# Sharing the low-half probability subtraction between GpSimd and the Vector engine, with one completion semaphore per engine

A Trainium2 kernel in raw Bass, reviewed for correctness before it was run.

## The reference

~~~python
import numpy as np
import jax
import jax.numpy as jnp
def _softmax(x, axis=-1):
    return jax.nn.softmax(x, axis=axis)
def _gelu(x):
    return jax.nn.gelu(x, approximate=True)
def _silu(x):
    return jax.nn.silu(x)
def _sigmoid(x):
    return jax.nn.sigmoid(x)
def _layernorm(x, axis=-1, eps=1e-05):
    m = jnp.mean(x, axis=axis, keepdims=True)
    v = jnp.var(x, axis=axis, keepdims=True)
    return (x - m) / jnp.sqrt(v + eps)
def _scatter_add(tgt, idx, src, axis=0):
    return tgt.at[idx].add(src)
def _segment_sum(src, seg, n):
    return jax.ops.segment_sum(src, seg, n)
kernel_name = 'mk_seq_preln_d1_jaxref_r8_21dd88'
def setup_inputs(seed: int=0):
    np.random.seed(seed)
    _w = jnp.asarray
    def _L0_attn_setup():
        import jax, jax.numpy as jnp
        import numpy as np
        import math
        D_MODEL, N_HEADS, D_K, D_C, D_HR = (128, 8, 128, 32, 32)
        B, S = (4, 256)
        key = jax.random.key(seed)
        ks = jax.random.split(key, 17)
        def lin(k, fan_in, fan_out):
            lim = 1.0 / math.sqrt(fan_in)
            kw, kb = jax.random.split(k)
            W = jax.random.uniform(kw, (fan_in, fan_out), jnp.float32, -lim, lim)
            b = jax.random.uniform(kb, (fan_out,), jnp.float32, -lim, lim)
            return (W, b)
        W_DQ, b_DQ = lin(ks[0], D_MODEL, D_C)
        W_UQ, b_UQ = lin(ks[1], D_C, N_HEADS * D_K)
        W_DKV, b_DKV = lin(ks[2], D_MODEL, D_C)
        W_UK, b_UK = lin(ks[3], D_C, N_HEADS * D_K)
        W_UV, b_UV = lin(ks[4], D_C, N_HEADS * D_K)
        W_QR, b_QR = lin(ks[5], D_C, N_HEADS * D_HR)
        W_KR, b_KR = lin(ks[6], D_MODEL, D_HR)
        W_O, b_O = lin(ks[7], N_HEADS * D_K, D_MODEL)
        h_t = jax.random.normal(ks[8], (B, S, D_MODEL), jnp.float32)
        return {'h_t': h_t, 'W_DQ': W_DQ, 'b_DQ': b_DQ, 'W_UQ': W_UQ, 'b_UQ': b_UQ, 'W_DKV': W_DKV, 'b_DKV': b_DKV, 'W_UK': W_UK, 'b_UK': b_UK, 'W_UV': W_UV, 'b_UV': b_UV, 'W_QR': W_QR, 'b_QR': b_QR, 'W_KR': W_KR, 'b_KR': b_KR, 'W_O': W_O, 'b_O': b_O}
    _L0_attn_in = _L0_attn_setup()
    def _L0_ffn_setup():
        import jax, jax.numpy as jnp
        import numpy as np
        BLOCK = 16
        _GRID = jnp.array([0.0, 0.5, 1.0, 1.5, 2.0, 3.0, 4.0, 6.0], dtype=jnp.float32)
        _MID = jnp.array([0.25, 0.75, 1.25, 1.75, 2.5, 3.5, 5.0], dtype=jnp.float32)
        def fp4_quant_dequant(x):
            shape = x.shape
            xb = x.reshape(shape[:-1] + (shape[-1] // BLOCK, BLOCK))
            scale = jnp.max(jnp.abs(xb), axis=-1, keepdims=True) / 6.0
            scale = jnp.maximum(scale, jnp.float32(1e-12))
            xn = xb / scale
            idx = jnp.searchsorted(_MID, jnp.abs(xn))
            q = _GRID[idx] * jnp.sign(xn) * scale
            return q.reshape(shape)
        def fp4_linear(x, w):
            xq = fp4_quant_dequant(x)
            wq = fp4_quant_dequant(w)
            return jnp.einsum('bsk,nk->bsn', xq, wq)
        key = jax.random.key(seed)
        k1, k2, k3, k4 = jax.random.split(key, 4)
        H, I = (128, 352)
        x = jax.random.normal(k1, (4, 512, H), dtype=jnp.float32)
        w_gate = jax.random.normal(k2, (I, H), dtype=jnp.float32) * 0.02
        w_up = jax.random.normal(k3, (I, H), dtype=jnp.float32) * 0.02
        w_down = jax.random.normal(k4, (H, I), dtype=jnp.float32) * 0.02
        return {'x': x, 'w_gate': w_gate, 'w_up': w_up, 'w_down': w_down}
    _L0_ffn_in = _L0_ffn_setup()
    _d = {'L0_attn_h_t': _L0_attn_in['h_t'], 'L0_attn_W_DQ': _L0_attn_in['W_DQ'], 'L0_attn_b_DQ': _L0_attn_in['b_DQ'], 'L0_attn_W_UQ': _L0_attn_in['W_UQ'], 'L0_attn_b_UQ': _L0_attn_in['b_UQ'], 'L0_attn_W_DKV': _L0_attn_in['W_DKV'], 'L0_attn_b_DKV': _L0_attn_in['b_DKV'], 'L0_attn_W_UK': _L0_attn_in['W_UK'], 'L0_attn_b_UK': _L0_attn_in['b_UK'], 'L0_attn_W_UV': _L0_attn_in['W_UV'], 'L0_attn_b_UV': _L0_attn_in['b_UV'], 'L0_attn_W_QR': _L0_attn_in['W_QR'], 'L0_attn_b_QR': _L0_attn_in['b_QR'], 'L0_attn_W_KR': _L0_attn_in['W_KR'], 'L0_attn_b_KR': _L0_attn_in['b_KR'], 'L0_attn_W_O': _L0_attn_in['W_O'], 'L0_attn_b_O': _L0_attn_in['b_O'], 'L0_ffn_w_gate': _L0_ffn_in['w_gate'], 'L0_ffn_w_up': _L0_ffn_in['w_up'], 'L0_ffn_w_down': _L0_ffn_in['w_down']}
    _x0 = _d['L0_attn_h_t']
    _d['L0_attn_h_t'] = jax.random.normal(jax.random.fold_in(jax.random.key(seed), 1), (8, 1024, 128), dtype=_x0.dtype)
    del _x0
    return _d
def reference(L0_attn_h_t, L0_attn_W_DQ, L0_attn_b_DQ, L0_attn_W_UQ, L0_attn_b_UQ, L0_attn_W_DKV, L0_attn_b_DKV, L0_attn_W_UK, L0_attn_b_UK, L0_attn_W_UV, L0_attn_b_UV, L0_attn_W_QR, L0_attn_b_QR, L0_attn_W_KR, L0_attn_b_KR, L0_attn_W_O, L0_attn_b_O, L0_ffn_w_gate, L0_ffn_w_up, L0_ffn_w_down):
    def _L0_attn_ref(h_t, W_DQ, b_DQ, W_UQ, b_UQ, W_DKV, b_DKV, W_UK, b_UK, W_UV, b_UV, W_QR, b_QR, W_KR, b_KR, W_O, b_O):
        import jax, jax.numpy as jnp
        import numpy as np
        import math
        D_MODEL, N_HEADS, D_K, D_C, D_HR = (128, 8, 128, 32, 32)
        B, S = (4, 256)
        b, s, _ = h_t.shape
        c_q = h_t @ W_DQ + b_DQ
        c_kv = h_t @ W_DKV + b_DKV
        q_c = (c_q @ W_UQ + b_UQ).reshape(b, s, N_HEADS, D_K).transpose(0, 2, 1, 3)
        k_c = (c_kv @ W_UK + b_UK).reshape(b, s, N_HEADS, D_K).transpose(0, 2, 1, 3)
        v_c = (c_kv @ W_UV + b_UV).reshape(b, s, N_HEADS, D_K).transpose(0, 2, 1, 3)
        q_r = (c_q @ W_QR + b_QR).reshape(b, s, N_HEADS, D_HR).transpose(0, 2, 1, 3)
        k_r = (h_t @ W_KR + b_KR)[:, None, :, :]
        k_r = jnp.broadcast_to(k_r, (b, N_HEADS, s, D_HR))
        q = jnp.concatenate([q_c, q_r], axis=-1)
        k = jnp.concatenate([k_c, k_r], axis=-1)
        scale = 1.0 / math.sqrt(D_K + D_HR)
        scores = jnp.einsum('bhsd,bhtd->bhst', q, k) * scale
        attn = jax.nn.softmax(scores, axis=-1)
        o = jnp.einsum('bhst,bhtd->bhsd', attn, v_c)
        o = o.transpose(0, 2, 1, 3).reshape(b, s, N_HEADS * D_K)
        return o @ W_O + b_O
    def _L0_ffn_ref(x, w_gate, w_up, w_down):
        import jax, jax.numpy as jnp
        import numpy as np
        BLOCK = 16
        _GRID = jnp.array([0.0, 0.5, 1.0, 1.5, 2.0, 3.0, 4.0, 6.0], dtype=jnp.float32)
        _MID = jnp.array([0.25, 0.75, 1.25, 1.75, 2.5, 3.5, 5.0], dtype=jnp.float32)
        def fp4_quant_dequant(x):
            shape = x.shape
            xb = x.reshape(shape[:-1] + (shape[-1] // BLOCK, BLOCK))
            scale = jnp.max(jnp.abs(xb), axis=-1, keepdims=True) / 6.0
            scale = jnp.maximum(scale, jnp.float32(1e-12))
            xn = xb / scale
            idx = jnp.searchsorted(_MID, jnp.abs(xn))
            q = _GRID[idx] * jnp.sign(xn) * scale
            return q.reshape(shape)
        def fp4_linear(x, w):
            xq = fp4_quant_dequant(x)
            wq = fp4_quant_dequant(w)
            return jnp.einsum('bsk,nk->bsn', xq, wq)
        gate = fp4_linear(x, w_gate)
        y = fp4_linear(x, w_up)
        h = jax.nn.silu(gate) * y
        return fp4_linear(h, w_down)
    x = L0_attn_h_t
    x = x + _L0_attn_ref(_layernorm(x, axis=-1), L0_attn_W_DQ, L0_attn_b_DQ, L0_attn_W_UQ, L0_attn_b_UQ, L0_attn_W_DKV, L0_attn_b_DKV, L0_attn_W_UK, L0_attn_b_UK, L0_attn_W_UV, L0_attn_b_UV, L0_attn_W_QR, L0_attn_b_QR, L0_attn_W_KR, L0_attn_b_KR, L0_attn_W_O, L0_attn_b_O)
    x = x + _L0_ffn_ref(_layernorm(x, axis=-1), L0_ffn_w_gate, L0_ffn_w_up, L0_ffn_w_down)
    return x
_drawn_inputs = setup_inputs
def setup_inputs(seed=0):
    import zlib
    import numpy as np
    out = dict(_drawn_inputs(seed))
    spreads = {}
    factors = {'L0_attn_W_DQ': 8.0,
     'L0_attn_b_DQ': 8.0,
     'L0_attn_W_UQ': 8.0,
     'L0_attn_b_UQ': 8.0,
     'L0_attn_W_DKV': 8.0,
     'L0_attn_b_DKV': 4.212,
     'L0_attn_W_UK': 8.0,
     'L0_attn_b_UK': 8.0,
     'L0_attn_W_UV': 3.285,
     'L0_attn_W_QR': 8.0,
     'L0_attn_b_QR': 8.0,
     'L0_attn_W_KR': 8.0,
     'L0_attn_b_KR': 8.0,
     'L0_attn_b_O': 2.979,
     'L0_ffn_w_gate': 5.741,
     'L0_ffn_w_up': 5.637,
     'L0_ffn_w_down': 5.66}
    for name, (base, spread) in spreads.items():
        noise = np.random.default_rng([zlib.crc32(name.encode()), seed]).standard_normal(out[name].shape)
        drawn = base * np.exp(spread * noise) if base else spread * noise
        out[name] = jnp.asarray(drawn.astype(out[name].dtype))
    for name, factor in factors.items():
        out[name] = (out[name] * factor).astype(out[name].dtype)
    return out
~~~

## The kernel before

This version passed the check below.

Parts that the change does not touch are left out, as marked.

~~~python
from contextlib import ExitStack
import concourse.bass as bass
from concourse import mybir
F32 = mybir.dt.float32
F32R = mybir.dt.float32r
BF16 = mybir.dt.bfloat16
F16 = mybir.dt.float16
U32 = mybir.dt.uint32
ALU = mybir.AluOpType
ACT = mybir.ActivationFunctionType
AX = mybir.AxisListType
P = 128
LN_EPS = 1e-5
FP4_BLOCK = 16
FP4_MAX = 6.0
FP4_MIN_SCALE = 1e-12
EXPONENT_BITS = 0x7F800000
ROUND_HALF = 1.5 * 2.0 ** 22
TIES_DOWN = 1.0 - 2.0 ** -24
class Chain:
    def __init__(self, sem, per_pass):
        self.sem, self.per_pass = sem, per_pass
# ... lines 23 to 37 left out
def mla_fp4_ffn_kernel(nc, x, W_DQ, b_DQ, W_UQ, b_UQ, W_DKV, b_DKV, W_UK, b_UK, W_UV, b_UV,
                       W_QR, b_QR, W_KR, b_KR, W_O, b_O, w_gate, w_up, w_down, out):
    B, S, D = x.shape
    DC = W_DQ.shape[1]
    DR = W_KR.shape[1]
    H = W_QR.shape[1] // DR
    DK = W_UQ.shape[1] // H
    I = w_gate.shape[0]
    LAT = DC + DR
    NT = S // P
    HALF = 512
    NSTEP = 2 * NT
    CW = 3 * DC + 1
    SCALE = float(DK + DR) ** -0.5
    NRING = 8
    RUSES = NSTEP // NRING
    LAG = 4
    QK = 3 * DC + 2
    IK = [(k, min(P, I - k)) for k in range(0, I, P)]
    NIK = len(IK)
    NB_H = I // FP4_BLOCK
    NX2 = 4
    PLEAD = NSTEP + 7
    NQ = 4
    assert 2 * LAT == P and D == P and DK == P and NT * P == S and H == NT
    with ExitStack() as ctx:
        def sb(name, shape, dt=F32):
            return ctx.enter_context(nc.sbuf_tensor(name, shape, dt))
        def bank(name):
            return ctx.enter_context(nc.psum_tensor(name, [P, HALF], F32))
        def sem(name):
            return ctx.enter_context(nc.semaphore(name))
        scores_ps = [bank(f"scores_ps{i}") for i in range(2)]
        rowmax_ps = [bank(f"rowmax_ps{i}") for i in range(2)]
        values_ps = [bank(f"values_ps{i}") for i in range(2)]
        miscA, miscB = bank("miscA"), bank("miscB")
        misc = [miscA, miscB]
        q_bank = [miscB, miscA]
        STEADY = (miscB, miscB, miscB, values_ps[1], miscB, miscB, miscA)
        piece_bank = [miscB, values_ps[0]]
        lead_bank = rowmax_ps + values_ps
        TAIL = (rowmax_ps[0], rowmax_ps[1], scores_ps[0], miscB, miscA, scores_ps[1], values_ps[0])
        ident = sb("ident", [P, P])
        ones_row = sb("ones_row", [1, P])
        minus_half = sb("minus_half", [P, NT])
# ... lines 83 to 128 left out
        shift_lo = sb("shift_lo", [NT, P], F32R)
        prob = sb("prob", [P, NRING, HALF])
        prob_lo = sb("prob_lo", [P, NRING, HALF], F16)
        prob_hi = prob[:, :, :].bitcast(BF16).rearrange("p r (n two) -> p r n two", two=2)[:, :, :, 1]
        ctx_sum = sb("ctx_sum", [P, 2, 4, DC])
        row_sum_inv = sb("row_sum_inv", [P, 2, 4])
# ... lines 135 to 152 left out
        quant_h = [sb(f"quant_h{i}", [P, n]) for i, n in enumerate((NB_H,) * 3 + (I, I))]
        x_loaded = sem("x_loaded")
        down_w_loaded, up_w_loaded, ffn_w_loaded = sem("down_w_loaded"), sem("up_w_loaded"), sem("ffn_w_loaded")
        res_loaded = [sem(f"res_loaded{i}") for i in range(2)]
        out_stored = [sem(f"out_stored{i}") for i in range(2)]
        consts_ready, ident_zeroed = sem("consts_ready"), sem("ident_zeroed")
        setup_pe, setup_act, absorb_ready = sem("setup_pe"), sem("setup_act"), sem("absorb_ready")
        chain_s = Chain(sem("chain_s"), 9 * (2 * NIK + 1))
        var_ready, rstd_ready = sem("var_ready"), sem("rstd_ready")
        minus_mean_ready, xn_ready = sem("minus_mean_ready"), sem("xn_ready")
        xn_transposed, xn_t_ready = sem("xn_transposed"), sem("xn_t_ready")
        k_projected, k_hi_ready, k_lo_ready = sem("k_projected"), sem("k_hi_ready"), sem("k_lo_ready")
        cq_projected, cq_hi_ready, cq_ready = sem("cq_projected"), sem("cq_hi_ready"), sem("cq_ready")
        c_projected, c_ready = sem("c_projected"), sem("c_ready")
        chain_ln, chain_c = Chain(sem("chain_ln"), 4), Chain(sem("chain_c"), 4)
        q_projected, q_hi_ready = sem("q_projected"), sem("q_hi_ready")
        q_rest, q_lo_ready = sem("q_rest"), sem("q_lo_ready")
        probe_ready, probe_reduced = sem("probe_ready"), sem("probe_reduced")
        max_ready, max_transposed = sem("max_ready"), sem("max_transposed")
        shift_ready, shift_loaded = sem("shift_ready"), sem("shift_loaded")
        scores_ready, prob_ready, prob_lo_ready = sem("scores_ready"), sem("prob_ready"), sem("prob_lo_ready")
        prob_used = [sem(f"prob_used{i}") for i in range(NRING)]
        values_used = [sem(f"values_used{i}") for i in range(2)]
        chain_h = Chain(sem("chain_h"), 2)
        ctx_transposed, ctx_t_ready = sem("ctx_transposed"), sem("ctx_t_ready")
        attn_out, x2_ready = sem("attn_out"), sem("x2_ready")
        var2_ready, rstd2_ready = sem("var2_ready"), sem("rstd2_ready")
        xq_ready, xq_transposed, xq_t_ready = sem("xq_ready"), sem("xq_transposed"), sem("xq_t_ready")
        gate_up, tanh_ready, gated_ready = sem("gate_up"), sem("tanh_ready"), sem("gated_ready")
        hidden_ready, hq_ready = sem("hidden_ready"), sem("hq_ready")
        hq_transposed, hq_t_ready = sem("hq_transposed"), sem("hq_t_ready")
        down, y_ready = sem("down"), sem("y_ready")
        chain_x, chain_h2 = Chain(sem("chain_x"), 11), Chain(sem("chain_h2"), 8)
        N_DOWN_W, N_UP_W, N_FFN_W = 10, 10, 5
        W_TURNED = 3 * DC + 2
        def cols(half):
            return slice(half * HALF, (half + 1) * HALF)
        class Quantizer:
            def __init__(self, chain, temps, src, dst):
                rows, n = src.shape
                self.chain, self.src, self.dst = chain, self.blocks(src), self.blocks(dst)
                self.max, self.scale, self.inv = (t[:rows, :n // FP4_BLOCK] for t in temps[:3])
                self.a, self.b = (t[:rows, :n] for t in temps[3:])
            def blocks(self, t):
                return t.rearrange("p (n k) -> p n k", k=FP4_BLOCK)
            def spread(self, t):
                return t.unsqueeze(2).to_broadcast([t.shape[0], t.shape[1], FP4_BLOCK])
            def largest(self):
                self.chain.wait()
# ... lines 202 to 212 left out
                self.chain.wait()
                self.chain.mark(nc.vector.tensor_scalar(self.b.bitcast(U32), self.a.bitcast(U32), EXPONENT_BITS, None,
                                                        ALU.bitwise_and))
            def steps(self):
                self.chain.wait()
                self.chain.mark(nc.vector.tensor_scalar(self.b, self.b, 1.0, ROUND_HALF, ALU.max, ALU.mult))
            def add(self):
                self.chain.wait()
                self.chain.mark(nc.vector.scalar_tensor_tensor(out=self.a, in0=self.a, scalar=TIES_DOWN, in1=self.b,
                                                               op0=ALU.mult, op1=ALU.add))
            def subtract(self):
                self.chain.wait()
                self.chain.mark(nc.vector.tensor_tensor(self.a, self.a, self.b, ALU.subtract))
            def store(self):
                self.chain.wait()
                return nc.vector.tensor_tensor(self.dst, self.blocks(self.a), self.spread(self.scale), ALU.mult)
        def tile_of(b, h, stage):
            back = stage - 1
            bb, j = (b - 1, h - back) if h >= back else (b - 2, h - back + NT)
            return bb, j, b * H + h - NT - back
        def in_stage(b, h, stage):
            return not isinstance(b, int) or b * H + h - NT - (stage - 1) >= 0
        def all_batches(eng, batch):
            batch(0, 0)
            batch(1, 1)
            with eng.Fori(1, B // 2 - 1) as p:
                batch(2 * p, 0)
                batch(2 * p + 1, 1)
            batch(B - 2, 0)
            batch(B - 1, 1)
        block = ctx.enter_context(nc.Block())
        @block.sync
        def _(sp):
            def row(v):
                return v.rearrange("(a n) -> a n", a=1)
            def column(v):
                return v.rearrange("(p a) -> p a", a=1)
            def again(w, times):
                return w.unsqueeze(0).to_broadcast([times] + list(w.shape))
            loads = []
            def load(signal, dst, src):
# ... lines 254 to 298 left out
            def batch(b, par):
                last = isinstance(b, int) and b == B - 1
                for h in range(H):
                    if in_stage(b, h, 1):
                        load_residual(*tile_of(b, h, 1))
                    if h == 3 and not (isinstance(b, int) and b + 2 >= B):
                        load_x(b + 2)
                    if not (last and h == H - 1):
# ... lines 307 to 320 left out
            for r in range(2):
                sp.wait_ge(out_stored[r], 16 * (B * NT // 2 + 1))
        @block.gpsimd
        def _(pool):
            pool.memset(ident[:, :], 0.0).then_inc(ident_zeroed, 1)
            pool.wait_ge(ident_zeroed, 1)
            pool.affine_select(out=ident[:, :], in_=ident[:, :], compare_op=ALU.not_equal, fill=1.0, base=0,
                               pattern=[[-1, P]], channel_multiplier=1).then_inc(consts_ready, 1)
            def inverse_std(b):
                pool.wait_ge(var_ready, b + 1)
                pool.tensor_tensor(rstd[:, :], var_eps[:, :], minus_half[:, :], ALU.pow).then_inc(rstd_ready, 1)
            def inverse_std2(i):
                pool.wait_ge(var2_ready, i + 1)
                pool.tensor_tensor(rstd2[:, :], var_eps2[:, :], minus_half[:, 0:1], ALU.pow).then_inc(rstd2_ready, 1)
            def batch(b, par):
                last = isinstance(b, int) and b == B - 1
                for h in range(H):
                    n = b * H + h
                    for u in range(NSTEP):
                        r = u % NRING
                        pool.wait_ge(prob_ready, NSTEP * n + u + 1)
                        pool.tensor_tensor(prob_lo[:, r, :], prob[:, r, :], prob_hi[:, r, :], ALU.subtract)\
                            .then_inc(prob_lo_ready, 1)
                        if u == 6 and in_stage(b, h, 1):
                            inverse_std2(n - NT)
                        if u == 10 and h == 0 and not last:
                            inverse_std(b + 1)
            pool.wait_ge(consts_ready, 11)
            inverse_std(0)
            all_batches(pool, batch)
            for j in range(NT):
                inverse_std2((B - 1) * NT + j)
        @block.scalar
        def _(act):
            W3 = 3 * DC
            def normalize_x(b, j):
                if j == 0:
                    act.wait_ge(minus_mean_ready, b + 1)
                ins = nc.scalar.activation(xn[:, j, :], x_in[:, j, :], ACT.Identity, bias=minus_mean[:, j:j + 1],
                                           scale=rstd[:, j:j + 1])
                if j % (NT // 2) == NT // 2 - 1:
                    ins.then_inc(xn_ready, 1)
            def copy_xn_t(b, half, src):
# ... lines 364 to 394 left out
            def copy_ffn_weights(g):
                act.wait_ge(setup_pe, 6 + g)
                if g < 2:
                    nc.scalar.copy(wgu_t[:, g, :], miscB[:, 0:I]).then_inc(setup_act, 1)
                else:
                    for t, (k, m) in enumerate(IK):
                        ins = nc.scalar.copy(wdown_t[0:m, t, :], miscB[0:m, t * P:(t + 1) * P])
                    ins.then_inc(setup_act, 1)
            def batch(b, par):
                last = isinstance(b, int) and b == B - 1
                for h in range(H):
                    n = b * H + h
                    i = n - NT
                    nxt = 1 - par
                    for u in range(NSTEP):
                        r = u % NRING
                        act.wait_ge(scores_ready, NSTEP * n + u + 1)
                        act.wait_ge(prob_used[r], RUSES * n + u // NRING + 1)
                        nc.scalar.activation(prob[:, r, :], scores_ps[u % 2][:, :], ACT.Exp).then_inc(prob_ready, 1)
                        if not (last and h + 2 >= H):
                            if u in (0, 2):
# ... lines 416 to 418 left out
                        if u == 0 and not last:
                            if h == 4:
                                keys_high(b + 1, nxt, 1, piece_bank[1])
                            if h == 5:
                                cq_high(b + 1, nxt, 1, piece_bank[1])
                        if u == 2 and in_stage(b, h, 1):
                            copy_context_t(i, STEADY[0])
                        if u == 6 and in_stage(b, h, 2):
                            tanh(i - 1, STEADY[3])
                        if u in (4, 6, 8) and isinstance(b, int) and b == 0 and h == H - 1:
                            copy_ffn_weights(u // 2 - 2)
                        if u in (7, 8, 9, 10) and h in (1, 2) and not last:
# ... lines 431 to 433 left out
                        if u == 12 and not last:
                            if h in (1, 2):
                                copy_xn_t(b + 1, h - 1, piece_bank[0])
                            if h == 3:
                                keys_high(b + 1, nxt, 0, piece_bank[0])
                            if h == 4:
                                cq_high(b + 1, nxt, 0, piece_bank[0])
                        if u == 15 and in_stage(b, h, 1):
                            copy_xq_t(i, STEADY[2])
# ... lines 443 to 496 left out
        def _(dve):
            for half in range(2):
                nc.vector.memset(row_sum_inv[:, half, :], 1.0).then_inc(values_used[half], 1)
            for r in range(NRING):
                nc.vector.memset(prob_lo[:, r, 0:1], 0.0).then_inc(prob_used[r], 1)
            nc.vector.memset(ones_row[:, :], 1.0).then_inc(consts_ready, 1)
            nc.vector.memset(minus_half[:, :], -0.5).then_inc(consts_ready, 1)
# ... lines 504 to 515 left out
            def statistics(b):
# ... lines 517 to 520 left out
                nc.vector.tensor_tensor(total, stats[:, :, 1], stats[:, :, 4], ALU.add)
                nc.vector.tensor_tensor(diff, stats[:, :, 1], stats[:, :, 4], ALU.subtract)
                chain_ln.link(nc.vector.tensor_tensor(squares, stats[:, :, 2], stats[:, :, 5], ALU.add))
                nc.vector.tensor_scalar(mean[:, :], total, 0.5, None, ALU.mult)
# ... lines 525 to 533 left out
            def keys_low(b, par, half, src):
                dve.wait_ge(k_hi_ready, 6 * b + 3 * half + 1)
                nc.vector.scalar_tensor_tensor(out=keys[par][LAT:P, cols(half)], in0=src[LAT:P, :],
                                               scalar=bias_k[LAT:P, 0:1], in1=k_hi2[LAT:P, cols(half)],
                                               op0=ALU.add, op1=ALU.subtract).then_inc(k_lo_ready, 1)
            def cq_low(b, par, half, src):
                dve.wait_ge(cq_hi_ready, 2 * b + half + 1)
                rows = slice(DC, 2 * DC)
                nc.vector.scalar_tensor_tensor(out=cq[par][rows, cols(half)], in0=src[rows, :],
                                               scalar=bias_q[rows, 0:1], in1=cq[par][rows, cols(half)],
                                               op0=ALU.add, op1=ALU.subtract).then_inc(cq_ready, 1)
            def split_values(b, par, src):
                chain_c.begin(dve, b)
                dve.wait_ge(c_projected, b + 1)
                cp = src[:, 0:NT * DC].rearrange("p (j d) -> p j d", d=DC)
                chain_c.link(nc.vector.tensor_tensor(c_full[:, :, :], cp, bias_c[:, :].unsqueeze(1).to_broadcast([P, NT, DC]),
                                                     ALU.add))
                hi, mid, lo = (cval[par][:, :, (2 - k) * DC:(3 - k) * DC] for k in range(3))
                chain_c.link(nc.vector.tensor_copy(hi, c_full[:, :, :]))
                chain_c.link(nc.vector.tensor_tensor(c_rest[:, :, :], c_full[:, :, :], hi, ALU.subtract))
                chain_c.link(nc.vector.tensor_copy(mid, c_rest[:, :, :]))
                nc.vector.tensor_tensor(lo, c_rest[:, :, :], mid, ALU.subtract).then_inc(c_ready, 1)
                chain_c.end()
            def probe_max(n, h, k, src):
                dve.wait_ge(probe_ready, NSTEP * n + k + 1)
                nc.vector.tensor_reduce(tile_max[:, h % 2, k // 2, k % 2:k % 2 + 1], src[:, :], AX.X, ALU.max)\
                    .then_inc(probe_reduced, 1)
            def max_of_rows(n, h):
                dve.wait_ge(probe_reduced, NSTEP * (n + 1))
                nc.vector.tensor_reduce(row_max[:, :], tile_max[:, h % 2, :, :], AX.X, ALU.max).then_inc(max_ready, 1)
            def shift_high(n):
                dve.wait_ge(max_transposed, n + 1)
                nc.vector.tensor_scalar(shift_hi[:, :], miscA[0:NT, 0:P], -1.0, None, ALU.mult).then_inc(shift_ready, 1)
            def shift_low(n):
                dve.wait_ge(shift_ready, 2 * n + 1)
                nc.vector.scalar_tensor_tensor(out=shift_lo[:, :], in0=miscA[0:NT, 0:P], scalar=-1.0, in1=shift_hi[:, :],
                                               op0=ALU.mult, op1=ALU.subtract).then_inc(shift_ready, 1)
            def normalize(n, h, par, half):
                chain_h.begin(dve, n)
                chain_h.n = half
                dve.wait_ge(prob_used[NRING - 1], RUSES * n + (half + 1) * RUSES // 2 + 1)
                acc = values_ps[half][:, 0:4 * CW].rearrange("p (s c) -> p s c", c=CW)
                nc.vector.tensor_reduce(ctx_sum[:, half, :, :], acc[:, :, 0:3 * DC].rearrange("p s (k d) -> p s d k", k=3),
                                        AX.X, ALU.add)
                chain_h.link(nc.vector.reciprocal(row_sum_inv[:, half, :], acc[:, :, 3 * DC]))
                nc.vector.tensor_tensor(context[par][:, 4 * half:4 * half + 4, h * DC:(h + 1) * DC], ctx_sum[:, half, :, :],
                                        row_sum_inv[:, half, :].unsqueeze(2).to_broadcast([P, 4, DC]),
                                        ALU.mult).then_inc(values_used[half], 1)
# ... lines 582 to 594 left out
            def normalize_x2(j, i):
                dve.wait_ge(rstd2_ready, i + 1)
                chain_x.mark(nc.vector.tensor_scalar(x2n[:, :], x2[:, j % NX2, :], mean_var2[:, 0:1], rstd2[:, 0:1],
                                                     ALU.subtract, ALU.mult))
            def gate(i, gate_ps):
                dve.wait_ge(tanh_ready, i + 1)
# ... lines 601 to 610 left out
                hquant.largest()
            def add_out(b, j, i, src):
                dve.wait_ge(down, i + 1)
                dve.wait_ge(out_stored[j % 2], 16 * (b * (NT // 2) + j // 2 + 1))
                nc.vector.tensor_tensor(y[:, j % 2, :], src[:, 0:D], x2[:, j % NX2, :], ALU.add).then_inc(y_ready, 1)
            xquant = Quantizer(chain_x, quant_x, x2n[:, :], xq[:, :])
            hquant = Quantizer(chain_h2, quant_h, hidden[:, :], hq[:, :])
            def weight_quantizer(t):
                if t == 2 * NIK:
                    return Quantizer(chain_s, quant_h, wdown_raw[:, :], wq_down[:, :])
                rows = IK[t % NIK][1]
                return Quantizer(chain_s, quant_h, wraw[0:rows, t, :], wq_x[0:rows, t, :])
            def batch(b, par):
                last = isinstance(b, int) and b == B - 1
                for h in range(H):
                    n = b * H + h
                    i = n - NT
                    nxt = 1 - par
                    s1, s2, s3 = (in_stage(b, h, k) for k in (1, 2, 3))
                    def probe_step(u):
                        ahead, k = (u + PLEAD) // NSTEP, (u + PLEAD) % NSTEP
                        if not (last and h + ahead >= H):
                            probe_max(n + ahead, h + ahead, k, rowmax_ps[k % 2])
                    weights = isinstance(b, int) and b == 0 and h < 2 * NIK + 1
                    if weights:
                        wquant = weight_quantizer(h)
                        if h == 0:
                            dve.wait_ge(ffn_w_loaded, 16 * N_FFN_W)
                            chain_s.begin(dve, 0)
                    probe_step(0)
                    if h == 1 and not last:
                        minus_mean_scaled(b + 1)
                    if s3:
                        chain_h2.resume(dve, i - 2, 3)
                        hquant.divide()
                    probe_step(1)
                    if s3:
                        hquant.exponents()
                    if h == 0 and not last:
                        row_statistics(b + 1, 0)
                    if s3:
# ... lines 652 to 655 left out
                    if not last:
                        if h == 4:
                            keys_low(b + 1, nxt, 1, piece_bank[1])
                        if h == 5:
                            cq_low(b + 1, nxt, 1, piece_bank[1])
                    probe_step(3)
                    if s3:
                        hquant.subtract()
                    probe_step(4)
                    if not (isinstance(b, int) and b == 0 and h == 0):
                        normalize(n - 1, (h - 1) % H, par if h > 0 else nxt, 1)
                    probe_step(5)
                    if weights:
# ... lines 669 to 728 left out
                    if weights:
                        wquant.subtract()
                    if s1:
                        xquant.steps()
                    if s1:
                        xquant.add()
                    if s1:
                        xquant.subtract()
                    probe_step(13)
                    if weights:
# ... lines 739 to 742 left out
                    if not last:
                        if h == 3:
                            keys_low(b + 1, nxt, 0, piece_bank[0])
                        if h == 4:
                            cq_low(b + 1, nxt, 0, piece_bank[0])
                        if h == 5:
                            split_values(b + 1, nxt, piece_bank[0])
                    normalize(n, h, par, 0)
                    probe_step(14)
# ... lines 752 to 780 left out
            for k in range(PLEAD):
                probe_max(k // NSTEP, k // NSTEP, k % NSTEP, lead_bank[k % 4])
                if k == NSTEP - 1:
                    max_of_rows(0, 0)
                if k == NSTEP + 3:
                    shift_high(0)
                    shift_low(0)
# ... lines 788 to 797 left out
            for k in range(NT + 2):
# ... lines 799 to 813 left out
                if s1:
                    xquant.divide()
                hquant.subtract()
                if s1:
                    xquant.exponents()
# ... lines 819 to 828 left out
                if s1:
                    xquant.subtract()
                if s2:
                    largest_hidden(i - 1)
# ... lines 833 to 847 left out
        def _(pe):
# ... lines 849 to 880 left out
            def probe(n, h, k, par):
                if k == 0:
                    pe.wait_ge(q_hi_ready, 2 * (n + 1))
                    pe.wait_ge(q_lo_ready, 2 * (n + 1))
                pe.wait_ge(probe_reduced, NSTEP * n + k - 1)
                probe_product(h, k, par, rowmax_ps[k % 2])
            def probe_product(h, k, par, dst):
                j, half = k // 2, k % 2
                mm(dst[:, :], q_hi[h % NQ][:, j * P:(j + 1) * P], keys[par][:, cols(half)],
                   start=True, stop=True).then_inc(probe_ready, 1)
            def turn_max(n):
                pe.wait_ge(max_ready, n + 1)
                tr(miscA[0:NT, 0:P], row_max[:, :], ident[:, :]).then_inc(max_transposed, 1)
            def score(n, h, u, par):
                half, t = u // NT, u % NT
                if u == 0:
                    pe.wait_ge(shift_loaded, 32 * (n + 1))
                    pe.wait_ge(q_lo_ready, 2 * (n + 1))
                if not (isinstance(n, int) and n == 0 and u < 2):
                    pe.wait_ge(prob_ready, NSTEP * n + u - 1)
                to = scores_ps[u % 2]
                mm(to[:, :], keys[par][:, t * P:(t + 1) * P], q_hi[h % NQ][:, cols(half)], start=True, stop=False)
                mm(to[:, :], keys_one[par][:, t * P:(t + 1) * P], q_lo[h % NQ][:, cols(half)], start=False, stop=True)\
                    .then_inc(scores_ready, 1)
            def values(n, v, par):
                half, t, r = v // NT, v % NT, v % NRING
                if t == 0:
                    pe.wait_ge(values_used[half], n + 1)
                pe.wait_ge(prob_ready, NSTEP * n + v + 1)
                pe.wait_ge(prob_lo_ready, NSTEP * n + v + 1)
                for s in range(4):
                    blk = slice(s * P, (s + 1) * P)
                    mm(values_ps[half][:, s * CW:(s + 1) * CW], prob_hi[:, r, blk], cval[par][:, t, 0:CW],
                       start=(t == 0 and s == 0), stop=False, skip_group_check=True)
                    last = mm(values_ps[half][:, s * CW + DC:(s + 1) * CW], prob_lo[:, r, blk], cval[par][:, t, DC:CW],
                              start=False, stop=(t == NT - 1), skip_group_check=True)
                last.then_inc(prob_used[r], 1)
            def turn_context(b, j, par, dst):
                pe.wait_ge(values_used[j // 4], (b + 1) * H + 1)
                for k in range(2):
                    last = tr(dst[:, k * P:(k + 1) * P], context[par][:, j, k * P:(k + 1) * P], ident[:, :])
                last.then_inc(ctx_transposed, 1)
            def attention_out(i, dst, k):
                if k == 0:
                    pe.wait_ge(ctx_t_ready, i + 1)
                mm(dst[:, 0:D], context_t[:, k * P:(k + 1) * P], wvo[:, k, :], start=(k == 0), stop=False)
                if k == 0:
                    return
                mm(dst[:, 0:D], ones_row[:, :], bias_row[:, :], start=False, stop=True).then_inc(attn_out, 1)
            def turn_xq(i, dst):
# ... lines 931 to 948 left out
            def turn_ffn_weights(g):
                if g == 0:
                    pe.wait_ge(chain_s.sem, chain_s.per_pass)
                else:
                    pe.wait_ge(setup_act, 7 + g)
                for t, (k, m) in enumerate(IK):
                    if g < 2:
                        last = tr(miscB[:, k:k + m], wq_x[0:m, g * NIK + t, :], ident[0:m, 0:m])
                    else:
                        last = tr(miscB[0:m, t * P:(t + 1) * P], wq_down[:, k:k + m], ident[:, :])
                last.then_inc(setup_pe, 1)
            def batch(b, par):
                last = isinstance(b, int) and b == B - 1
                for h in range(H):
                    n = b * H + h
                    i = n - NT
                    nxt = 1 - par
                    s1, s2, s3 = (in_stage(b, h, k) for k in (1, 2, 3))
                    for u in range(NSTEP):
                        score(n, h, u, par)
                        ahead, k = (u + PLEAD) // NSTEP, (u + PLEAD) % NSTEP
                        if not (last and h + ahead >= H):
                            probe(n + ahead, (h + ahead) % H, k, par if h + ahead < H else nxt)
                        if not (last and h + 2 >= H):
                            if u == 0:
                                if in_stage(b, h - 1, 1):
                                    pe.wait_ge(xq_t_ready, i)
                                project_q((h + 2) % H, 0, par if h + 2 < H else nxt)
                        if u == 0 and not last and h in (4, 5):
                            pe.wait_ge(values_used[0], n + 1)
                            (project_keys if h == 4 else project_cq)(b + 1, 1, piece_bank[1])
                        if u == 2:
                            if in_stage(b, h, 4):
                                pe.wait_ge(y_ready, i - 2)
                            if not (last and h + 2 >= H):
                                project_q((h + 2) % H, 1, par if h + 2 < H else nxt)
                                pe.wait_ge(q_lo_ready, 2 * (n + 2) + 1)
                            elif s1:
                                pe.wait_ge(xq_t_ready, i)
                            if s1:
                                turn_context(b - 1, h, nxt, STEADY[0])
                        if u in (4, 6, 8) and isinstance(b, int) and b == 0 and h == H - 1:
                            turn_ffn_weights(u // 2 - 2)
                        if u == 4 and not last:
# ... lines 993 to 1012 left out
                        if u == 12:
                            if isinstance(b, int) and b == 0 and h == H - 1:
                                pe.wait_ge(setup_act, 10)
                            if s3:
# ... lines 1017 to 1032 left out
                        if u == 14:
                            if not (last and h + 1 >= H):
                                pe.wait_ge(shift_ready, 2 * (n + 2))
                            if s3:
                                down_out(i - 2, STEADY[6])
                        if u == 15:
                            if not last:
                                if h in (1, 2):
                                    pe.wait_ge(xn_t_ready, 2 * (b + 1) + h)
                                if h == 3:
                                    keys_read(b + 1, 0)
                                if h == 4:
                                    cq_read(b + 1, 0)
                                if h == 5:
                                    pe.wait_ge(c_ready, b + 2)
                            if s1:
                                turn_xq(i, STEADY[2])
                        if u % 2:
                            for v in (u - LAG - 1, u - LAG):
                                if v >= 0:
                                    values(n, v, par)
                                elif not (isinstance(b, int) and b == 0 and h == 0):
                                    values(n - 1, NSTEP + v, par if h > 0 else nxt)
                        if u in (1, 3) and not (last and h + 2 >= H):
                            subtract_high(n + 2, h + 2, u // 2)
            pe.wait_ge(consts_ready, 11)
            for half in range(2):
                transpose_xn(0, half, misc[half])
            pe.wait_ge(down_w_loaded, 16 * N_DOWN_W)
            for half in range(2):
                project_keys(0, half, misc[half])
            pe.wait_ge(up_w_loaded, 16 * N_UP_W)
            W = DC + 1
            for h in range(H):
                hc = slice(h * DK, (h + 1) * DK)
                dst, at = scores_ps[h // 4], h % 4 * W_TURNED
                tr(dst[:, at:at + W], wuq[:, hc], ident[0:W, 0:W])
                tr(dst[:, at + W:at + W + DC], wuk[:, hc], ident[0:DC, 0:DC])
                last = tr(dst[:, at + W + DC:at + 2 * W + DC], wuv[:, hc], ident[0:W, 0:W])
                if h % 4 == 3:
                    last.then_inc(setup_pe, 1)
            for half in range(2):
                keys_read(0, half)
# ... lines 1076 to 1096 left out
            mm(rowmax_ps[1][0:1, 0:D], ones_row[:, 0:1], bo_row[:, :], start=False, stop=True).then_inc(setup_pe, 1)
            for half in range(2):
                subtract_high(0, 0, half)
            for half in range(2):
                q_read(0, half)
                project_q(1, half, 0)
            for half in range(2):
                subtract_high(1, 1, half)
            pe.wait_ge(setup_act, 7)
            for k in range(PLEAD):
                if k >= 4:
                    pe.wait_ge(probe_reduced, k - 3)
                probe_product(k // NSTEP, k % NSTEP, 0, lead_bank[k % 4])
                if k == NSTEP + 2:
                    q_read(1, 1)
                    turn_max(0)
            q_read(1, 0)
            pe.wait_ge(c_ready, 1)
            all_batches(pe, batch)
            for u in range(LAG):
                values(B * H - 1, NSTEP - LAG + u, 1)
            pe.wait_ge(values_used[0], B * H + 1)
            turn_context(B - 1, 0, 1, TAIL[0])
            for k in range(2):
                attention_out((B - 1) * NT, TAIL[1], k)
            for k in range(NT + 2):
                i = (B - 1) * NT + k
                pe.wait_ge(y_ready, i - 2)
                if k < NT + 1:
                    pe.wait_ge(hidden_ready, i - 1)
                    gate_product(i - 1, TAIL[3])
                    up_product(i - 1, TAIL[4])
                if k + 1 < NT:
                    turn_context(B - 1, k + 1, 1, TAIL[0])
                    pe.wait_ge(x2_ready, i + 1)
                    for part in range(2):
                        attention_out(i + 1, TAIL[1], part)
                turn_hq(i - 2, TAIL[5])
                if k < NT:
                    turn_xq(i, TAIL[2])
                down_out(i - 2, TAIL[6])
_INS = ['h_t', 'W_DQ', 'b_DQ', 'W_UQ', 'b_UQ', 'W_DKV', 'b_DKV', 'W_UK', 'b_UK', 'W_UV', 'b_UV', 'W_QR', 'b_QR',
        'W_KR', 'b_KR', 'W_O', 'b_O']
_INS = [f'L0_attn_{n}' for n in _INS] + ['L0_ffn_w_gate', 'L0_ffn_w_up', 'L0_ffn_w_down']
_OUTS = [((8, 1024, 128), 'float32')]
def kernel(**inputs):
# ... lines 1143 to 1148 left out
    for name in _INS:
        a = _np.ascontiguousarray(inputs[name])
        arrays[f"in_{name}_dram"] = a
        args.append(nc.dram_tensor(f"in_{name}_dram", a.shape, _mybir.dt.from_np(a.dtype), kind="ExternalInput").ap())
    for i, (shape, dtype) in enumerate(_OUTS):
        dt = _mybir.dt.from_np(_np.dtype(dtype))
        args.append(nc.dram_tensor(f"out_{i}_dram", shape, dt, kind="ExternalOutput").ap())
    mla_fp4_ffn_kernel(nc, *args)
    r = _run(nc, [arrays], core_ids=[0])
    got = tuple(r.results[0][f"out_{i}_dram"] for i in range(len(_OUTS)))
    return got[0]
~~~

## The change

The subtraction that forms `prob_lo` from `prob` and `prob_hi` ran entirely on GpSimd. This version moves a static set of tiles per head to the Vector engine: three per head in the first batch, one per head in the steady state, and a denser set in the last head, where the Vector engine has no more row-maximum probes to reduce. The Vector engine does its share inside `probe_step`, three steps behind the scores. `prob_lo_ready` becomes `prob_lo_gpsimd` and `prob_lo_vector`, and the PE works out which one to await and at what count.

~~~diff
--- before.py
+++ after.py
@@ -58,8 +58,9 @@
     NB_H = I // FP4_BLOCK
     NX2 = 4
     PLEAD = NSTEP + 7
     NQ = 4
+    TILES, TILES_FIRST_BATCH, TILES_LAST_HEAD = (5,), (3, 7, 11), tuple(range(1, NSTEP - 2, 2))
     assert 2 * LAT == P and D == P and DK == P and NT * P == S and H == NT
     with ExitStack() as ctx:
         def sb(name, shape, dt=F32):
             return ctx.enter_context(nc.sbuf_tensor(name, shape, dt))
@@ -169,9 +170,10 @@
         q_rest, q_lo_ready = sem("q_rest"), sem("q_lo_ready")
         probe_ready, probe_reduced = sem("probe_ready"), sem("probe_reduced")
         max_ready, max_transposed = sem("max_ready"), sem("max_transposed")
         shift_ready, shift_loaded = sem("shift_ready"), sem("shift_loaded")
-        scores_ready, prob_ready, prob_lo_ready = sem("scores_ready"), sem("prob_ready"), sem("prob_lo_ready")
+        scores_ready, prob_ready = sem("scores_ready"), sem("prob_ready")
+        prob_lo_gpsimd, prob_lo_vector = sem("prob_lo_gpsimd"), sem("prob_lo_vector")
         prob_used = [sem(f"prob_used{i}") for i in range(NRING)]
         values_used = [sem(f"values_used{i}") for i in range(2)]
         chain_h = Chain(sem("chain_h"), 2)
         ctx_transposed, ctx_t_ready = sem("ctx_transposed"), sem("ctx_t_ready")
@@ -229,8 +231,18 @@
         def tile_of(b, h, stage):
             back = stage - 1
             bb, j = (b - 1, h - back) if h >= back else (b - 2, h - back + NT)
             return bb, j, b * H + h - NT - back
+        def vector_tiles(b, h):
+            if isinstance(b, int) and b == 0:
+                return TILES_FIRST_BATCH
+            if isinstance(b, int) and b == B - 1 and h == H - 1:
+                return TILES_LAST_HEAD
+            return TILES
+        def vector_tiles_before(b, h):
+            if isinstance(b, int) and b == 0:
+                return h * len(TILES_FIRST_BATCH)
+            return H * len(TILES_FIRST_BATCH) + (b * H + h - H) * len(TILES)
         def in_stage(b, h, stage):
             return not isinstance(b, int) or b * H + h - NT - (stage - 1) >= 0
         def all_batches(eng, batch):
             batch(0, 0)
@@ -337,11 +349,12 @@
                 for h in range(H):
                     n = b * H + h
                     for u in range(NSTEP):
                         r = u % NRING
-                        pool.wait_ge(prob_ready, NSTEP * n + u + 1)
-                        pool.tensor_tensor(prob_lo[:, r, :], prob[:, r, :], prob_hi[:, r, :], ALU.subtract)\
-                            .then_inc(prob_lo_ready, 1)
+                        if u not in vector_tiles(b, h):
+                            pool.wait_ge(prob_ready, NSTEP * n + u + 1)
+                            pool.tensor_tensor(prob_lo[:, r, :], prob[:, r, :], prob_hi[:, r, :], ALU.subtract)\
+                                .then_inc(prob_lo_gpsimd, 1)
                         if u == 6 and in_stage(b, h, 1):
                             inverse_std2(n - NT)
                         if u == 10 and h == 0 and not last:
                             inverse_std(b + 1)
@@ -557,8 +570,12 @@
             def probe_max(n, h, k, src):
                 dve.wait_ge(probe_ready, NSTEP * n + k + 1)
                 nc.vector.tensor_reduce(tile_max[:, h % 2, k // 2, k % 2:k % 2 + 1], src[:, :], AX.X, ALU.max)\
                     .then_inc(probe_reduced, 1)
+            def probabilities_low(n, u):
+                dve.wait_ge(prob_ready, NSTEP * n + u + 1)
+                r = u % NRING
+                nc.vector.tensor_tensor(prob_lo[:, r, :], prob[:, r, :], prob_hi[:, r, :], ALU.subtract).then_inc(prob_lo_vector, 1)
             def max_of_rows(n, h):
                 dve.wait_ge(probe_reduced, NSTEP * (n + 1))
                 nc.vector.tensor_reduce(row_max[:, :], tile_max[:, h % 2, :, :], AX.X, ALU.max).then_inc(max_ready, 1)
             def shift_high(n):
@@ -627,8 +644,10 @@
                     i = n - NT
                     nxt = 1 - par
                     s1, s2, s3 = (in_stage(b, h, k) for k in (1, 2, 3))
                     def probe_step(u):
+                        if u - 3 in vector_tiles(b, h):
+                            probabilities_low(n, u - 3)
                         ahead, k = (u + PLEAD) // NSTEP, (u + PLEAD) % NSTEP
                         if not (last and h + ahead >= H):
                             probe_max(n + ahead, h + ahead, k, rowmax_ps[k % 2])
                     weights = isinstance(b, int) and b == 0 and h < 2 * NIK + 1
@@ -901,14 +920,20 @@
                 to = scores_ps[u % 2]
                 mm(to[:, :], keys[par][:, t * P:(t + 1) * P], q_hi[h % NQ][:, cols(half)], start=True, stop=False)
                 mm(to[:, :], keys_one[par][:, t * P:(t + 1) * P], q_lo[h % NQ][:, cols(half)], start=False, stop=True)\
                     .then_inc(scores_ready, 1)
-            def values(n, v, par):
+            def values(b, h, v, par):
+                n = b * H + h
+                tiles, before = vector_tiles(b, h), vector_tiles_before(b, h)
                 half, t, r = v // NT, v % NT, v % NRING
                 if t == 0:
                     pe.wait_ge(values_used[half], n + 1)
                 pe.wait_ge(prob_ready, NSTEP * n + v + 1)
-                pe.wait_ge(prob_lo_ready, NSTEP * n + v + 1)
+                vector_before = sum(t < v for t in tiles)
+                if v in tiles:
+                    pe.wait_ge(prob_lo_vector, before + vector_before + 1)
+                else:
+                    pe.wait_ge(prob_lo_gpsimd, NSTEP * n - before + v - vector_before + 1)
                 for s in range(4):
                     blk = slice(s * P, (s + 1) * P)
                     mm(values_ps[half][:, s * CW:(s + 1) * CW], prob_hi[:, r, blk], cval[par][:, t, 0:CW],
                        start=(t == 0 and s == 0), stop=False, skip_group_check=True)
@@ -1049,11 +1074,11 @@
                                 turn_xq(i, STEADY[2])
                         if u % 2:
                             for v in (u - LAG - 1, u - LAG):
                                 if v >= 0:
-                                    values(n, v, par)
+                                    values(b, h, v, par)
                                 elif not (isinstance(b, int) and b == 0 and h == 0):
-                                    values(n - 1, NSTEP + v, par if h > 0 else nxt)
+                                    values(*((b, h - 1) if h > 0 else (b - 1, H - 1)), NSTEP + v, par if h > 0 else nxt)
                         if u in (1, 3) and not (last and h + 2 >= H):
                             subtract_high(n + 2, h + 2, u // 2)
             pe.wait_ge(consts_ready, 11)
             for half in range(2):
@@ -1113,9 +1138,9 @@
             q_read(1, 0)
             pe.wait_ge(c_ready, 1)
             all_batches(pe, batch)
             for u in range(LAG):
-                values(B * H - 1, NSTEP - LAG + u, 1)
+                values(B - 1, H - 1, NSTEP - LAG + u, 1)
             pe.wait_ge(values_used[0], B * H + 1)
             turn_context(B - 1, 0, 1, TAIL[0])
             for k in range(2):
                 attention_out((B - 1) * NT, TAIL[1], k)
~~~

## The check

The check is the build for the chip, then a run in the instruction-level simulator with its race detector on. The run must end, and the outputs must be finite and agree with the reference within bounds. The ways it can end:

A. it passes
B. a data race: two accesses to the same memory (SBUF, PSUM or DRAM) that nothing orders, a PSUM bank conflict among them
C. a semaphore race: a wait that different increments can meet, or an increment or clear that is not ordered with a wait and can change what the wait sees
D. deadlock or hang: instructions wait on each other for ever, whether the build finds the cycle, the simulator stops, or the run times out
E. NaN or inf turns up in an output or on the way
F. wrong values: finite, but they differ from the reference by more than the check allows
G. a read of memory that was never written or still holds another tile's data, or an access out of bounds
H. the build refuses the kernel: no space, an operand or instruction that the hardware rules do not allow, or a check of the builder such as low-precision accumulation
I. the chip stops the program with an error

## The review, before the run

**Sizes.** B = 8, H = 8, NSTEP = 16, NRING = 8, LAG = 4 and PLEAD = 23. The tile sets are `(5,)`, `(3, 7, 11)` and `tuple(range(1, NSTEP - 2, 2))`. The last is range(1, 14, 2), which is 1, 3, 5, 7, 9, 11, 13.

**Ring reuse of `prob_lo`.** Safe. A Vector write waits for `prob_ready` of its tile. ACT raises that only after `act.wait_ge(prob_used[r], ...)`, and the PE raises `prob_used[r]` after the matmuls that read the slot's previous contents. The same chain orders a GpSimd write in one turn of the slot against a Vector write in the next.

**Overwrite of `prob` while the Vector engine reads it.** Safe. ACT's next write to the slot waits for `prob_used[r]`, whose matmuls follow the wait on `prob_lo_vector` or `prob_lo_gpsimd`.

**Semaphore ownership.** Each new semaphore is raised by one engine, in program order, so no wait can be met by a different increment.

**Base counts.** `vector_tiles_before` gives 3h in batch 0, and 24 + (8b + h − 8) after it. At b = 1, h = 0 that is 24, which matches eight heads of three. For b a loop value, `isinstance` fails and the set is `TILES`, right for batches 2 to 5. The call for the previous head passes `(b - 1, H - 1)`; from b = 1 this selects batch 0's set, as it should. The GpSimd count `NSTEP * n - before + v - vector_before + 1` is consistent. The `t` in the generator does not disturb the outer `t`.

**Waiting order in the steady state.** At step 8 the Vector engine waits for the exponential of tile 5. PE `score(5)` precedes the PE's later probes, and those need only reductions two probes back. The ring slot needs a much older `values` call. No cycle appears. The batch 0 tiles 3, 7 and 11 fall at steps 6, 10 and 14, all of which exist.

**Operands.** The Vector instruction has the same operands and dtypes as the GpSimd one. All are in SBUF and start at partition 0. Numerics should not change.

**GpSimd side jobs.** `inverse_std2` and `inverse_std` stay outside the new `if`, so they still run at u = 6 and u = 10.

**Last head.** This deserves the least trust. The Vector engine issues tile t only when `if u - 3 in vector_tiles(b, h)` holds, that is at `probe_step(t + 3)`. Steps run from 0 to 15: a head has 16 probes, and a step 16 would repeat the reduction done by the next head's step 0. The largest tile reachable is therefore 12.

The last-head set contains 13, which would need `probe_step(16)`. GpSimd skips tile 13 because of `if u not in vector_tiles(b, h)`. No engine computes it.

The counts agree. Before the last head (n = 63) the Vector engine has raised `prob_lo_vector` 24 + 55 = 79 times. In the last head it issues tiles 1, 3, 5, 7, 9 and 11 at steps 4, 6, 8, 10, 12 and 14. The final value is 85.

After `all_batches`, the PE drains with `values(B - 1, H - 1, NSTEP - LAG + u, 1)` for tiles 12 to 15. Tile 12 is on GpSimd and passes. Tile 13 takes the branch `pe.wait_ge(prob_lo_vector, before + vector_before + 1)` = 79 + 6 + 1 = 86. The semaphore stops at 85, and no other code raises it.

The PE then never reaches tiles 14 and 15 or the tail. The final half-1 normalisation and the last batch's FFN wait on the PE. The stop comes at a wait placed before the matmul, so stale `prob_lo` is never read. A bound ending the set at 11, or a lag of two steps, would have kept the set and the schedule in agreement.

The hidden lines could change this only with an extra step in the last head. The diff adds none, and the earlier version had no reason for one.

Chances: A 4%, B 2%, C 1%, D 89%, E 0.5%, F 1%, G 1%, H 1%, I 0.5%.

Forecast: D

## The result

The version deadlocked.

~~~text
DeadlockException: Deadlock detected!
simulate(): machine quiescent with 44 timeline(s) still parked — deadlock:
  core 0 I-13533: parked on SemWait { wait: SyncWait { sync_type: semaphore, id: 151, ant_name: Some("prob_used7"), wait_mode: sem_ge_imm, wait_value: Some(129), wait_reg: None }, receive_overhead_ns: 7 }
  core 0 I-13534: parked on DeviceAcquire { device: Engine { engine: DVE, component: WAIT_STAGE }, role: OTHER, parts: DeviceParts { mask: 65535, mode: 0 } }
  core 0 I-13536: parked on DeviceAcquire { device: Engine { engine: DVE, component: WAIT_STAGE }, role: OTHER, parts: DeviceParts { mask: 65535, mode: 0 } }
  core 0 I-13538: parked on DeviceAcquire { device: Engine { engine: DVE, component: WAIT_STAGE }, role: OTHER, parts: DeviceParts { mask: 65535, mode: 0 } }
  core 0 I-2787: parked on SemWait { wait: SyncWait { sync_type: semaphore, id: 159, ant_name: Some("var2_ready"), wait_mode: sem_ge_imm, wait_value: Some(57), wait_reg: None }, receive_overhead_ns: 35 }
  core 0 I-2789: parked on DeviceAcquire { device: Engine { engine: Pool, component: WAIT_STAGE }, role: OTHER, parts: DeviceParts { mask: 65535, mode: 0 } }
  core 0 I-2791: parked on DeviceAcquire { device: Engine { engine: Pool, component: WAIT_STAGE }, role: OTHER, parts: DeviceParts { mask: 65535, mode: 0 } }
  core 0 I-2793: parked on DeviceAcquire { device: Engine { engine: Pool, component: WAIT_STAGE }, role: OTHER, parts: DeviceParts { mask: 65535, mode: 0 } }
  core 0 I-2795: parked on DeviceAcquire { device: Engine { engine: Pool, component: WAIT_STAGE }, role: OTHER, parts: DeviceParts { mask: 65535, mode: 0 } }
  core 0 I-2797: parked on DeviceAcquire { device: Engine { engine: Pool, component: WAIT_STAGE }, role: OTHER, parts: DeviceParts { mask: 65535, mode: 0 } }
  core 0 I-2799: parked on DeviceAcquire { device: Engine { engine: Pool, component: WAIT_STAGE }, role: OTHER, parts: DeviceParts { mask: 65535, mode: 0 } }
  core 0 I-2801: parked on DeviceAcquire { device: Engine { engine: Pool, component: WAIT_STAGE }, role: OTHER, parts: DeviceParts { mask: 65535, mode: 0 } }
  core 0 I-29186: parked on DeviceAcquire { device: Engine { engine: PE, component: WAIT_STAGE }, role: OTHER, parts: DeviceParts { mask: 65535, mode: 0 } }
  core 0 I-29186: parked on SemWait { wait: SyncWait { sync_type: semaphore, id: 143, ant_name: Some("prob_lo_vector"), wait_mode: sem_ge_imm, wait_value: Some(86), wait_reg: None }, receive_overhead_ns: 29 }
[cut]
~~~

## The repair

A later version passed the same check. Against the failing version:

~~~diff
--- before.py
+++ after.py
@@ -53,19 +53,19 @@
     RUSES = NSTEP // NRING
     LAG = 4
     QK = 3 * DC + 2
     IK = [(k, min(P, I - k)) for k in range(0, I, P)]
     NIK = len(IK)
     NB_H = I // FP4_BLOCK
     NX2 = 4
     PLEAD = NSTEP + 7
     NQ = 4
-    TILES, TILES_FIRST_BATCH, TILES_LAST_HEAD = (5,), (3, 7, 11), tuple(range(1, NSTEP - 2, 2))
+    TILES, TILES_FIRST_BATCH, TILES_LAST_HEAD = (5,), (3, 7, 11), tuple(range(1, NSTEP - 3, 2))
     assert 2 * LAT == P and D == P and DK == P and NT * P == S and H == NT
     with ExitStack() as ctx:
         def sb(name, shape, dt=F32):
             return ctx.enter_context(nc.sbuf_tensor(name, shape, dt))
         def bank(name):
             return ctx.enter_context(nc.psum_tensor(name, [P, HALF], F32))
         def sem(name):
             return ctx.enter_context(nc.semaphore(name))
         scores_ps = [bank(f"scores_ps{i}") for i in range(2)]
@@ -232,22 +232,23 @@
             back = stage - 1
             bb, j = (b - 1, h - back) if h >= back else (b - 2, h - back + NT)
             return bb, j, b * H + h - NT - back
         def vector_tiles(b, h):
             if isinstance(b, int) and b == 0:
                 return TILES_FIRST_BATCH
             if isinstance(b, int) and b == B - 1 and h == H - 1:
                 return TILES_LAST_HEAD
             return TILES
-        def vector_tiles_before(b, h):
+        def tiles_before(b, h, vector):
+            first, other = ((len(t) if vector else NSTEP - len(t)) for t in (TILES_FIRST_BATCH, TILES))
             if isinstance(b, int) and b == 0:
-                return h * len(TILES_FIRST_BATCH)
-            return H * len(TILES_FIRST_BATCH) + (b * H + h - H) * len(TILES)
+                return h * first
+            return other * H * b + (other * h + H * (first - other))
         def in_stage(b, h, stage):
             return not isinstance(b, int) or b * H + h - NT - (stage - 1) >= 0
         def all_batches(eng, batch):
             batch(0, 0)
             batch(1, 1)
             with eng.Fori(1, B // 2 - 1) as p:
                 batch(2 * p, 0)
                 batch(2 * p + 1, 1)
             batch(B - 2, 0)
@@ -917,28 +918,28 @@
                     pe.wait_ge(q_lo_ready, 2 * (n + 1))
                 if not (isinstance(n, int) and n == 0 and u < 2):
                     pe.wait_ge(prob_ready, NSTEP * n + u - 1)
                 to = scores_ps[u % 2]
                 mm(to[:, :], keys[par][:, t * P:(t + 1) * P], q_hi[h % NQ][:, cols(half)], start=True, stop=False)
                 mm(to[:, :], keys_one[par][:, t * P:(t + 1) * P], q_lo[h % NQ][:, cols(half)], start=False, stop=True)\
                     .then_inc(scores_ready, 1)
             def values(b, h, v, par):
                 n = b * H + h
-                tiles, before = vector_tiles(b, h), vector_tiles_before(b, h)
+                tiles = vector_tiles(b, h)
                 half, t, r = v // NT, v % NT, v % NRING
                 if t == 0:
                     pe.wait_ge(values_used[half], n + 1)
                 pe.wait_ge(prob_ready, NSTEP * n + v + 1)
                 vector_before = sum(t < v for t in tiles)
                 if v in tiles:
-                    pe.wait_ge(prob_lo_vector, before + vector_before + 1)
+                    pe.wait_ge(prob_lo_vector, tiles_before(b, h, True) + vector_before + 1)
                 else:
-                    pe.wait_ge(prob_lo_gpsimd, NSTEP * n - before + v - vector_before + 1)
+                    pe.wait_ge(prob_lo_gpsimd, tiles_before(b, h, False) + v - vector_before + 1)
                 for s in range(4):
                     blk = slice(s * P, (s + 1) * P)
                     mm(values_ps[half][:, s * CW:(s + 1) * CW], prob_hi[:, r, blk], cval[par][:, t, 0:CW],
                        start=(t == 0 and s == 0), stop=False, skip_group_check=True)
                     last = mm(values_ps[half][:, s * CW + DC:(s + 1) * CW], prob_lo[:, r, blk], cval[par][:, t, DC:CW],
                               start=False, stop=(t == NT - 1), skip_group_check=True)
                 last.then_inc(prob_used[r], 1)
             def turn_context(b, j, par, dst):
                 pe.wait_ge(values_used[j // 4], (b + 1) * H + 1)
~~~

## Which parts matter

Each of these was run through the same check:

- the repair without its part at lines 62 to 62 (from `TILES, TILES_FIRST_BATCH, TILES_LAST_HEAD = (5,), (3, 7, 11), tuple(ra`) of the failing version: deadlocked, as before

## Why

**The fault.** Two places must agree on which engine computes each tile of the last head. The set comes from `tuple(range(1, NSTEP - 2, 2))`, which with NSTEP = 16 is 1, 3, 5, 7, 9, 11, 13. GpSimd leaves out every member of it with `if u not in vector_tiles(b, h)`.

The Vector engine computes a member only inside `probe_step(u)`, under `if u - 3 in vector_tiles(b, h)`. Tile 13 would need step 16. A head has steps 0 to 15, so tile 12 is the highest the test can reach. Neither engine forms tile 13.

**The count.** Heads before the last one raise `prob_lo_vector` 8 × 3 + 55 × 1 = 79 times. In the last head, n = 63, the Vector engine does tiles 1, 3, 5, 7, 9 and 11 at steps 4, 6, 8, 10, 12 and 14. The semaphore ends at 85.

The PE leaves `all_batches` and drains tiles 12 to 15 with `values(B - 1, H - 1, NSTEP - LAG + u, 1)`. Tile 12 waits on the GpSimd semaphore. Tile 13 takes `pe.wait_ge(prob_lo_vector, before + vector_before + 1)`, which is 79 + 6 + 1 = 86. The report shows this wait with value 86.

**Who waits for whom.** The only increment of `prob_lo_vector` is in `probabilities_low`, called from `probe_step` inside the Vector engine's `batch`. The Vector engine has already left that code. It is parked on `prob_used7` at 129.

In `normalize` the wait value is RUSES·n + half + 2, so 129 fits only n = 63, half = 1. That is the memset's 1 plus two uses per head over 64 heads, so it includes tile 15 of the last head. The PE would raise it two `values` calls after the one where it is stopped. So the PE waits for an increment no remaining code makes, and the Vector engine waits for the PE.

GpSimd is past its batches too. `var2_ready` at 57 is `inverse_std2(56)`, the first call of its tail loop; the code that raises it is in lines left out.

**The repair.** The line that matters is `tuple(range(1, NSTEP - 3, 2))`, which gives 1, 3, 5, 7, 9, 11. Tile 13 returns to GpSimd, and the PE's test `v in tiles` sends it to the GpSimd semaphore. With the repair's `tiles_before` the wait is 929 + 13 − 6 + 1 = 937, exactly what GpSimd raises: 8 × 13 + 55 × 15 = 929 before this head, then tile 13 as its eighth. This is a cure: the missing subtraction is now done. The repair without this line deadlocked as before.

The change from `vector_tiles_before` to `tiles_before` has nothing to do with this deadlock. It yields the same numbers: 8b + h + 16 for the Vector engine after batch 0, and 120b + 15h − 16 for GpSimd, both before and after. It only writes the expression in another form.

**Not settled.** The one-line change alone was not run, though the arithmetic says its waits equal those of the full repair. The report prints the awaited value and not the semaphore's current one, so 85 comes from counting. Part of the Vector `batch`, and the call that starts the last `normalize`, are in lines left out.

## On a chip

It would hang on a chip as well: the PE waits for a count that no instruction can raise, and the final outputs are never produced. This rests on the code and on the Trainium skill's page "Debugging Trainium Hangs", which names an unsatisfiable set of semaphore waits as a cause of kernel hangs.

## The review in hindsight

The review was right, and the forecast matched the result. The deciding step was to take the largest member of each tile set through the consumer's offset: "The last-head set contains 13, which would need `probe_step(16)`", set beside the GpSimd skip, with the conclusion "No engine computes it."

It then counted the semaphore to 85 against a wait of 86, and 86 is the value in the report. It also named the follow-on stop, that "The final half-1 normalisation and the last batch's FFN wait on the PE", and the Vector engine's wait on `prob_used7` at 129 shows the normalisation's part of this.

Its first suggested cure, "A bound ending the set at 11", is the line that matters in the repair that passed. The second, a lag of two steps, was not run.

## What to carry to other kernels

When work is split between engines by a static set, check that every index skipped by one engine is issued by the other, taking the largest and smallest members through any lag in the issuing loop. Do this for each variant of the set: here the sets for the first batch and the steady state fit the schedule, and only the last head's did not. Then compare the final value of each completion semaphore with the largest value awaited, including the waits in the drain after the loop.
